# A change to a kernel

A Trainium2 kernel in raw Bass. Each change is traced through the code before it is run; then its result is given, and at the end why.

## The inputs

From the reference program:

~~~python
kernel_name = 'mk_adj_resnorm_d1_adj_1024_81715f'
_drawn_inputs = setup_inputs
def setup_inputs(seed: int = 0):
    np.random.seed(seed)
    _w = jnp.asarray
    def _rec_inputs():
        import jax
        import jax.numpy as jnp
        _gk = jax.random.key(seed)
        x = -0.0002422 + 1 * jax.random.normal(jax.random.fold_in(_gk, 1), (128, 64, 1024), jnp.float32)
        _a = jax.random.bernoulli(jax.random.fold_in(_gk, 2), 0.0625, (128, 64, 64))
        _a = jnp.logical_or(_a, jnp.swapaxes(_a, -1, -2))
        _a = jnp.logical_or(_a, jnp.eye(64, dtype=bool))
        adj = _a.astype(jnp.int32)
        return x, adj
    x, adj = _rec_inputs()
    def _L0_gnn_setup():
        import jax, jax.numpy as jnp
        import numpy as np
        IN_DIM = 1024
        OUT_DIM = 1024
        BATCH = 256
        NUM_OBJS = 100
        key = jax.random.key(seed)
        k1, k2, k3, k4, k5 = jax.random.split(key, 5)
        stdv = 1.0 / np.sqrt(OUT_DIM)
        feature = jax.random.normal(k1, (BATCH, NUM_OBJS, IN_DIM), dtype=jnp.float32)
        graph = jax.random.randint(k2, (BATCH, NUM_OBJS, NUM_OBJS), 0, 2, dtype=jnp.int32)
        weight = jax.random.uniform(k3, (IN_DIM, OUT_DIM), dtype=jnp.float32, minval=-stdv, maxval=stdv)
        wq = jax.random.uniform(k4, (IN_DIM, OUT_DIM), dtype=jnp.float32, minval=-stdv, maxval=stdv)
        wk = jax.random.uniform(k5, (IN_DIM, OUT_DIM), dtype=jnp.float32, minval=-stdv, maxval=stdv)
        return {'feature': feature, 'graph': graph, 'weight': weight, 'wq': wq, 'wk': wk}
    _L0_gnn_all = _L0_gnn_setup()
    _L0_gnn_in = {k: v for k, v in _L0_gnn_all.items() if k in ('weight', 'wq', 'wk', )}
    del _L0_gnn_all
    return {
        "x": x,
        "adj": adj,
        "L0_gnn_weight": _L0_gnn_in["weight"],
        "L0_gnn_wq": _L0_gnn_in["wq"],
        "L0_gnn_wk": _L0_gnn_in["wk"],
    }
def setup_inputs(seed=0):
    import zlib
    import numpy as np
    out = dict(_drawn_inputs(seed))
    spreads = {}
    factors = {}
    for name, (base, spread) in spreads.items():
        noise = np.random.default_rng([zlib.crc32(name.encode()), seed]).standard_normal(out[name].shape)
        drawn = base * np.exp(spread * noise) if base else spread * noise
        out[name] = jnp.asarray(drawn.astype(out[name].dtype))
    for name, factor in factors.items():
        out[name] = (out[name] * factor).astype(out[name].dtype)
    return out
~~~

## The kernel

This version passes the check below.

~~~python
import concourse.bass as bass
from concourse import mybir
from contextlib import ExitStack
P = 128
D = 1024
NODES = 64
ROWS = 8192
TILES = 4
GROUPS = ROWS // (TILES * P)
C = D // P
H = 512
EPS = 1e-5
BYTES = 4
def graph_attention_resnorm(nc: bass.Bass, x, x_t, adj_t, w_v, wq_t, wk_t, out):
    f32 = mybir.dt.float32
    f32r = mybir.dt.float32r
    i32 = mybir.dt.int32
    ALU = mybir.AluOpType
    ACT = mybir.ActivationFunctionType
    X = mybir.AxisListType.X
    ctx = ExitStack()
    with ctx:
        top = [(nc.sbuf_base + 31) // 32 * 32]
        def place(name, shape, dtype, at=None):
            size = BYTES
            for n in shape[1:]:
                size *= n
            offset = top[0] if at is None else at
            if at is None:
                top[0] += (size + 31) // 32 * 32
            return nc.alloc_sbuf_tensor_at(name, shape, dtype, offset=offset)
        KIB = 1024
        a0 = top[0]
        raw_wq = place("raw_wq", [P, 2, C, H], f32)
        raw_wk = place("raw_wk", [P, C, D], f32)
        m_hi = place("m_hi", [P, C, D], f32r, a0)
        m_lo = place("m_lo", [P, C, D], f32r, a0 + 32 * KIB)
        b0 = top[0]
        wk_hi = place("wk_hi", [P, C, D], f32r)
        wk_lo = place("wk_lo", [P, C, D], f32r)
        wv_hi = place("wv_hi", [P, C, D], f32r, b0)
        wv_lo = place("wv_lo", [P, C, D], f32r, b0 + 32 * KIB)
        c0 = top[0]
        wq_hi = place("wq_hi", [P, 2, C, H], f32r)
        wq_lo = place("wq_lo", [P, 2, C, H], f32r)
        xt_hi = place("xt_hi", [P, C, TILES * P], f32r, c0)
        yt = place("yt", [P, 2, TILES, 2, P], f32r, c0 + 16 * KIB)
        rows_a = place("rows_a", [P, D], f32, c0 + 24 * KIB)
        rows_b = place("rows_b", [P, D], f32, c0 + 28 * KIB)
        xt_lo = place("xt_lo", [P, C, TILES * P], f32r, c0 + 32 * KIB)
        v_split = place("v_split", [P, 2, 2, D], f32r, c0 + 48 * KIB)
        landing = place("landing", [P, 2, 4, P], f32)
        rows_c = place("rows_c", [P, D], f32)
        attn = place("attn", [P, TILES, 2, 2, NODES], f32r)
        gathered = place("gathered", [P, 2, D], f32)
        adj_int = place("adj_int", [P, TILES, NODES], i32)
        edge = place("edge", [P, TILES, NODES], f32)
        score = place("score", [P, TILES, NODES], f32)
        peak = place("peak", [P, TILES], f32)
        total = place("total", [P, TILES], f32)
        inv_total = place("inv_total", [P, TILES], f32)
        stats = place("stats", [P, TILES, 2, 6], f32)
        mean_var = place("mean_var", [P, TILES, 2], f32)
        var_eps = place("var_eps", [P, TILES], f32)
        rstd = place("rstd", [P, TILES], f32)
        minus_half = place("minus_half", [P, 1], f32)
        assert top[0] <= nc.sbuf_usable_end, (top[0], nc.sbuf_usable_end)
        ROWS_OF = [0, 1, 0, 2]
        rows = [rows_a, rows_b, rows_c]
        psum = ctx.enter_context(nc.psum_tensor("psum", [P, 8, H], f32))
        proj = [psum[:, 0, :], psum[:, 1, :]]
        score_sum = psum[:, 2:4, :].rearrange("p b (t n) -> p (b t) n", t=2)
        attended = [psum[:, 4 + 2 * b:6 + 2 * b, :].rearrange("p h n -> p (h n)") for b in range(2)]
        GRAPHS = [slice(0, NODES), slice(NODES, 2 * NODES)]
        def sem(name):
            return ctx.enter_context(nc.semaphore(name))
        raw_w_loaded = [sem(f"raw_w_loaded{n}") for n in range(4 * C)]
        w_hi_split, w_lo_split = sem("w_hi_split"), sem("w_lo_split")
        m_done, m_hi_ready, m_lo_ready = sem("m_done"), sem("m_hi_ready"), sem("m_lo_ready")
        landed = [sem(f"landed{n}") for n in range(2)]
        land_hi_split, land_lo_split = sem("land_hi_split"), sem("land_lo_split")
        y_done, y_hi_ready, y_lo_ready = sem("y_done"), sem("y_hi_ready"), sem("y_lo_ready")
        scores_done = sem("scores_done")
        xt_front_free = sem("xt_front_free")
        v_done, v_hi_ready, v_lo_ready = sem("v_done"), sem("v_hi_ready"), sem("v_lo_ready")
        attn_hi_ready, attn_ready = sem("attn_hi_ready"), sem("attn_ready")
        attended_done, gathered_ready = sem("attended_done"), sem("gathered_ready")
        residual_added = sem("residual_added")
        adj_loaded, edge_ready = sem("adj_loaded"), sem("edge_ready")
        scores_read = sem("scores_read")
        shifted, exp_done, softmax_step = sem("shifted"), sem("exp_done"), sem("softmax_step")
        stats_done, aggregated, var_ready = sem("stats_done"), sem("aggregated"), sem("var_ready")
        half_set, rstd_ready, normed = sem("half_set"), sem("rstd_ready"), sem("normed")
        rows_loaded = [sem(f"rows_loaded{n}") for n in range(3)]
        rows_stored = [sem(f"rows_stored{n}") for n in range(3)]
        def wait(eng, semaphore, count):
            if not isinstance(count, int) or count > 0:
                eng.wait_ge(semaphore, count)
        X0, W0 = 0, 2 * TILES
        X_PARTS = 2 * TILES
        def x_part(g, t, part):
            if isinstance(g, int) and g == 0:
                return X0 + 2 * t + part
            return g * X_PARTS + (2 * C + 2 * t + part)
        def rows_uses(g, t):
            return g * 2 + t // 2 if ROWS_OF[t] == 0 else g
        def land_count(g, t, part):
            if isinstance(g, int):
                return 16 * (x_part(g, t, part) // 2 + 1)
            return g * (16 * X_PARTS // 2) + 16 * (C + t + 1)
        def m_item(k):
            return 4 * (k // 8) + k % 4, k % 8 // 4
        W_PARTS = []
        for d in range(C):
            W_PARTS.append((raw_wq[:, 0, d, :], wq_hi[:, 0, d, :], wq_lo[:, 0, d, :], wq_t[0, d]))
            for h in range(2):
                o = slice(h * H, h * H + H)
                W_PARTS.append((raw_wk[:, d, o], wk_hi[:, d, o], wk_lo[:, d, o], wk_t[d, :, o]))
        for d in range(C):
            W_PARTS.append((raw_wq[:, 1, d, :], wq_hi[:, 1, d, :], wq_lo[:, 1, d, :], wq_t[1, d]))
        def every_group(eng, body):
            body(0, False, True)
            with eng.Fori(1, GROUPS - 1) as g:
                body(g, True, True)
            body(GROUPS - 1, True, False)
        block = ctx.enter_context(nc.Block())
        @block.sync
        def _(sp):
            def land(item, source):
                wait(sp, land_lo_split, item - 1)
                sp.dma_start(landing[:, item % 2, :, :].rearrange("p c n -> p (c n)"), source)\
                  .then_inc(landed[item % 2], 16)
            def land_x(g, t):
                for part in range(2):
                    wait(sp, land_lo_split, x_part(g, t, part) - 1)
                    sp.dma_start(landing[:, part, :, :], x_t[g, t, part]).then_inc(landed[part], 16)
            def load_rows(g, t):
                b = ROWS_OF[t]
                wait(sp, rows_stored[b], rows_uses(g, t) * 16)
                sp.dma_start(rows[b][:, :], x[g, t]).then_inc(rows_loaded[b], 16)
            def store_rows(g, t):
                b = ROWS_OF[t]
                wait(sp, normed, g * TILES + (t + 1))
                sp.dma_start(out[g, t], rows[b][:, :]).then_inc(rows_stored[b], 16)
            for n, (raw, _, _, source) in enumerate(W_PARTS):
                sp.dma_start(raw, source).then_inc(raw_w_loaded[n], 16)
            sp.dma_start(adj_int[:, :, :], adj_t[0]).then_inc(adj_loaded, 16)
            for t in range(TILES):
                land_x(0, t)
            for h in range(2):
                for c in range(C):
                    land(W0 + h * C + c, w_v[h, c])
            sp.wait_ge(m_done, 2 * C)
            def group(g, before, more):
                if more:
                    land_x(g + 1, 0)
                if before:
                    store_rows(g - 1, 2)
                    store_rows(g - 1, 3)
                for t in (0, 1, 3):
                    load_rows(g, t)
                if more:
                    land_x(g + 1, 1)
                    land_x(g + 1, 2)
                store_rows(g, 0)
                load_rows(g, 2)
                if more:
                    land_x(g + 1, 3)
                    sp.wait_ge(edge_ready, g + 1)
                    sp.dma_start(adj_int[:, :, :], adj_t[g + 1]).then_inc(adj_loaded, 16)
                store_rows(g, 1)
            every_group(sp, group)
            store_rows(GROUPS - 1, 2)
            store_rows(GROUPS - 1, 3)
            for b in range(3):
                sp.wait_ge(rows_stored[b], 16 * GROUPS * ROWS_OF.count(b))
        @block.tensor
        def _(pe):
            def passes(dst, left, right, first, last):
                nc.tensor.matmul(dst, left[0], right[0], start=first, stop=False)
                nc.tensor.matmul(dst, left[0], right[1], start=False, stop=False)
                return nc.tensor.matmul(dst, left[1], right[0], start=False, stop=last)
            def m_passes(k, d):
                i, h = m_item(k)
                q = slice(i % 4 * P, i % 4 * P + P)
                return passes(psum[:, k % 8, :], (wq_hi[:, i // 4, d, q], wq_lo[:, i // 4, d, q]),
                              (wk_hi[:, d, h * H:(h + 1) * H], wk_lo[:, d, h * H:(h + 1) * H]), d == 0, d == C - 1)
            for d in range(C):
                for k in range(8):
                    if k % 4 == 0:
                        pe.wait_ge(w_lo_split, 3 * d + 2 + k // 4)
                    last = m_passes(k, d)
                    if d == C - 1:
                        last.then_inc(m_done, 1)
            for k in range(8, 16):
                pe.wait_ge(m_lo_ready, k - 7)
                if k == 8:
                    pe.wait_ge(w_lo_split, 4 * C)
                for d in range(C):
                    last = m_passes(k, d)
                last.then_inc(m_done, 1)
            def y(g, oc):
                if oc < 2:
                    wait(pe, v_lo_ready, g * 8 + (oc - 1))
                else:
                    pe.wait_ge(y_lo_ready, g * 8 + (oc - 1))
                if isinstance(g, int) and g == 0 and oc in (0, 4):
                    pe.wait_ge(m_lo_ready, 12 if oc == 0 else 16)
                for c in range(C):
                    if oc == 0 and c % 4 == 0:
                        pe.wait_ge(land_lo_split, x_part(g, TILES - 1, c // 4) + 1)
                    o = slice(oc * P, oc * P + P)
                    last = passes(proj[oc % 2], (m_hi[:, c, o], m_lo[:, c, o]), (xt_hi[:, c, :], xt_lo[:, c, :]),
                                  c == 0, c == C - 1)
                last.then_inc(y_done, 1)
            def scores(g, oc):
                if oc == 0:
                    wait(pe, scores_read, g * 1)
                pe.wait_ge(y_lo_ready, g * 8 + (oc + 1))
                for t in range(TILES):
                    r = slice(t * P, t * P + P)
                    y_both = yt[:, oc % 2, t, :, :].rearrange("p s n -> p (s n)")
                    nc.tensor.matmul(score_sum[:, t, :], xt_hi[:, oc, r], y_both,
                                     start=(oc == 0 and t % 2 == 0), stop=False, skip_group_check=True)
                    last = nc.tensor.matmul(score_sum[:, t, :], xt_lo[:, oc, r], y_both,
                                            start=False, stop=(oc == C - 1 and t % 2 == 1), skip_group_check=True)
                last.then_inc(scores_done, 1)
            def v(g, t, h):
                if t == 0:
                    pe.wait_ge(y_lo_ready, g * 8 + (7 + h))
                else:
                    pe.wait_ge(v_lo_ready, g * 8 + (2 * t + h - 1))
                if isinstance(g, int) and g == 0 and t == 0:
                    pe.wait_ge(land_lo_split, W0 + C * (h + 1))
                r, o = slice(t * P, t * P + P), slice(h * H, h * H + H)
                for c in range(C):
                    last = passes(proj[h], (xt_hi[:, c, r], xt_lo[:, c, r]), (wv_hi[:, c, o], wv_lo[:, c, o]),
                                  c == 0, c == C - 1)
                    if h == 1 and c == 3:
                        last.then_inc(xt_front_free, 1)
                last.then_inc(v_done, 1)
            def attend(g, t):
                wait(pe, gathered_ready, g * 16 + 4 * t)
                if t == 0:
                    pe.wait_ge(attn_ready, g + 1)
                for h in range(2):
                    o = slice(h * H, h * H + H)
                    pe.wait_ge(v_lo_ready, g * 8 + (2 * t + h + 1))
                    for b in range(2):
                        last = nc.tensor.matmul(attended[b][:, o], attn[:, t, b, :, :].rearrange("p s n -> p (s n)"),
                                                v_split[:, t % 2, b, o], start=True, stop=True)
                    last.then_inc(attended_done, 1)
            def group(g, before, more):
                y(g, 0)
                y(g, 1)
                if before:
                    attend(g - 1, TILES - 1)
                scores(g, 0)
                for oc in range(2, C):
                    y(g, oc)
                    scores(g, oc - 1)
                v(g, 0, 0)
                scores(g, C - 1)
                v(g, 0, 1)
                for t in range(1, TILES):
                    v(g, t, 0)
                    if not more and t == TILES - 1:
                        attend(g, t - 1)
                        v(g, t, 1)
                    else:
                        v(g, t, 1)
                        attend(g, t - 1)
            every_group(pe, group)
            attend(GROUPS - 1, TILES - 1)
        @block.scalar
        def _(act):
            def high(dst, src):
                return nc.scalar.activation(dst, src, ACT.Copy)
            def m_high(k):
                i, h = m_item(k)
                act.wait_ge(m_done, k + 1)
                high(m_hi[:, i, h * H:(h + 1) * H], psum[:, k % 8, :]).then_inc(m_hi_ready, 1)
            def x_high(g, t, part):
                act.wait_ge(landed[part], land_count(g, t, part))
                high(xt_hi[:, 4 * part:4 * part + 4, t * P:t * P + P], landing[:, part, :, :])\
                    .then_inc(land_hi_split, 1)
            for n, (raw, w_hi, _, _) in enumerate(W_PARTS):
                act.wait_ge(raw_w_loaded[n], 16)
                high(w_hi, raw).then_inc(w_hi_split, 1)
            for k in range(8):
                m_high(k)
            for k in range(8, 16):
                x_high(0, (k - 8) // 2, k % 2)
                m_high(k)
            def wv_high(n):
                item = W0 + n
                act.wait_ge(landed[item % 2], 16 * (item // 2 + 1))
                high(wv_hi[:, n % C, n // C * H:(n // C + 1) * H],
                     landing[:, item % 2, :, :].rearrange("p c n -> p (c n)")).then_inc(land_hi_split, 1)
            def v_high(g, t, h):
                act.wait_ge(v_done, g * 8 + (2 * t + h + 1))
                if h == 0:
                    wait(act, attended_done, g * 8 + (2 * t - 2))
                for b, rows_b in enumerate(GRAPHS):
                    high(v_split[rows_b, t % 2, b, h * H:(h + 1) * H], proj[h][rows_b, :]).then_inc(v_hi_ready, 1)
            def gather(g, t):
                for h in range(2):
                    act.wait_ge(attended_done, g * 8 + (2 * t + h + 1))
                    o = slice(h * H, h * H + H)
                    for part in range(2):
                        wait(act, residual_added, g * 16 + (4 * t + 2 * h + part - 3))
                        for b in range(2):
                            last = nc.scalar.activation(gathered[GRAPHS[b], part, o], attended[b][GRAPHS[part], o],
                                                        ACT.Copy)
                        last.then_inc(gathered_ready, 1)
            def group(g, before, more):
                for oc in range(C):
                    act.wait_ge(y_done, g * 8 + (oc + 1))
                    wait(act, scores_done, g * 8 + (oc - 1))
                    high(yt[:, oc % 2, :, 0, :], proj[oc % 2].rearrange("p (t n) -> p t n", t=TILES))\
                        .then_inc(y_hi_ready, 1)
                    if not before:
                        wv_high(2 * oc)
                        wv_high(2 * oc + 1)
                    elif oc == 1:
                        gather(g - 1, TILES - 1)
                for t in range(TILES):
                    v_high(g, t, 0)
                    if more:
                        act.wait_ge(xt_front_free, g * TILES + (t + 1))
                        x_high(g + 1, t, 0)
                        act.wait_ge(v_done, g * 8 + (2 * t + 2))
                        x_high(g + 1, t, 1)
                    if not more and t == TILES - 1:
                        gather(g, t - 1)
                    v_high(g, t, 1)
                    if t == 0:
                        act.wait_ge(shifted, g + 1)
                        nc.scalar.activation(score[:, :, :], score[:, :, :], ACT.Exp).then_inc(exp_done, 1)
                    elif more or t < TILES - 1:
                        gather(g, t - 1)
            every_group(act, group)
            gather(GROUPS - 1, TILES - 1)
        @block.vector
        def _(dve):
            def low(dst, src, hi):
                return nc.vector.tensor_tensor(dst, src, hi.bitcast(f32), ALU.subtract)
            def m_low(k):
                i, h = m_item(k)
                o = slice(h * H, h * H + H)
                dve.wait_ge(m_hi_ready, k + 1)
                low(m_lo[:, i, o], psum[:, k % 8, :], m_hi[:, i, o]).then_inc(m_lo_ready, 1)
            def x_low(g, t, part):
                dve.wait_ge(land_hi_split, x_part(g, t, part) + 1)
                c, r = slice(4 * part, 4 * part + 4), slice(t * P, t * P + P)
                low(xt_lo[:, c, r], landing[:, part, :, :], xt_hi[:, c, r]).then_inc(land_lo_split, 1)
            for n, (raw, w_hi, w_lo, _) in enumerate(W_PARTS):
                dve.wait_ge(w_hi_split, n + 1)
                low(w_lo, raw, w_hi).then_inc(w_lo_split, 1)
            for k in range(8):
                m_low(k)
            for k in range(8, 16):
                x_low(0, (k - 8) // 2, k % 2)
                m_low(k)
            def wv_low(n):
                item = W0 + n
                o = slice(n // C * H, (n // C + 1) * H)
                dve.wait_ge(land_hi_split, item + 1)
                low(wv_lo[:, n % C, o], landing[:, item % 2, :, :].rearrange("p c n -> p (c n)"), wv_hi[:, n % C, o])\
                    .then_inc(land_lo_split, 1)
            def v_low(g, t, h):
                o = slice(h * H, h * H + H)
                for b in range(2):
                    dve.wait_ge(v_hi_ready, g * 16 + (4 * t + 2 * h + b + 1))
                    last = low(v_split[GRAPHS[1 - b], t % 2, b, o], proj[h][GRAPHS[b], :],
                               v_split[GRAPHS[b], t % 2, b, o])
                last.then_inc(v_lo_ready, 1)
            STEPS = 6
            def wide(column):
                return column.unsqueeze(2).to_broadcast([P, TILES, NODES])
            def step(g, n):
                dve.wait_ge(softmax_step, g * STEPS + n)
            def softmax_shift(g):
                dve.wait_ge(adj_loaded, g * 16 + 16)
                nc.vector.tensor_scalar(edge[:, :, :], adj_int[:, :, :], 0.0, None, ALU.not_equal)\
                    .then_inc(edge_ready, 1)
                dve.wait_ge(scores_done, g * 8 + 8)
                for s in GRAPHS:
                    last = nc.vector.tensor_copy(score[s, :, :], score_sum[s, :, P + s.start:P + s.stop])
                last.then_inc(softmax_step, 1)
                step(g, 1)
                for s in GRAPHS:
                    last = nc.vector.tensor_tensor(score[s, :, :], score_sum[s, :, s], score[s, :, :], ALU.add)
                last.then_inc(scores_read, 1)
                dve.wait_ge(scores_read, g + 1)
                dve.wait_ge(edge_ready, g + 1)
                flat = score[:, :, :].rearrange("p t n -> p (t n)")
                nc.vector.scalar_tensor_tensor(flat, flat, 0.0, edge[:, :, :].rearrange("p t n -> p (t n)"),
                                               ALU.max, ALU.mult).then_inc(softmax_step, 1)
                step(g, 2)
                nc.vector.reduce_max(peak[:, :], score[:, :, :], X).then_inc(softmax_step, 1)
                step(g, 3)
                nc.vector.tensor_tensor(score[:, :, :], score[:, :, :], wide(peak[:, :]), ALU.subtract)\
                    .then_inc(shifted, 1)
            def softmax_finish(g):
                dve.wait_ge(exp_done, g + 1)
                nc.vector.reduce_sum(total[:, :], score[:, :, :], X).then_inc(softmax_step, 1)
                step(g, 4)
                nc.vector.reciprocal(inv_total[:, :], total[:, :]).then_inc(softmax_step, 1)
                step(g, 5)
                nc.vector.tensor_tensor(score[:, :, :], score[:, :, :], wide(inv_total[:, :]), ALU.mult)\
                    .then_inc(softmax_step, 1)
                step(g, 6)
                wait(dve, attended_done, g * 8)
                for b in range(2):
                    for half in (b, 1 - b):
                        last = nc.vector.tensor_copy(attn[GRAPHS[half], :, b, 0, :], score[GRAPHS[b], :, :])
                last.then_inc(attn_hi_ready, 1)
                dve.wait_ge(attn_hi_ready, g + 1)
                for b in range(2):
                    for half in range(2):
                        last = low(attn[GRAPHS[half], :, b, 1, :], score[GRAPHS[b], :, :], attn[GRAPHS[b], :, b, 0, :])
                last.then_inc(attn_ready, 1)
            def residual(g, t):
                b = ROWS_OF[t]
                dve.wait_ge(rows_loaded[b], rows_uses(g, t) * 16 + 16)
                for h in range(2):
                    o = slice(h * H, h * H + H)
                    for part in range(2):
                        n = 4 * t + 2 * h + part + 1
                        dve.wait_ge(gathered_ready, g * 16 + n)
                        if part:
                            dve.wait_ge(residual_added, g * 16 + (n - 1))
                        nc.vector.tensor_tensor(rows[b][:, o], gathered[:, part, o], rows[b][:, o], ALU.add)\
                            .then_inc(residual_added, 1)
                    dve.wait_ge(residual_added, g * 16 + n)
                    nc.vector.bn_stats(stats[:, t, h, :], rows[b][:, o]).then_inc(stats_done, 2)
                dve.wait_ge(w_lo_split, 4 * C)
                dve.wait_ge(stats_done, g * 16 + n)
                nc.vector.bn_aggr(mean_var[:, t, :], stats[:, t, :, :].rearrange("p h s -> p (h s)"))\
                    .then_inc(aggregated, 1)
                dve.wait_ge(aggregated, g * TILES + (t + 1))
                nc.vector.tensor_scalar(var_eps[:, t:t + 1], mean_var[:, t, 1:2], EPS, None, ALU.add)\
                    .then_inc(var_ready, 1)
            def normalise(g, t):
                dve.wait_ge(rstd_ready, g * TILES + (t + 1))
                r = rows[ROWS_OF[t]]
                nc.vector.tensor_scalar(r[:, :], r[:, :], mean_var[:, t, 0:1], rstd[:, t:t + 1],
                                        ALU.subtract, ALU.mult).then_inc(normed, 1)
            def group(g, before, more):
                for oc in range(C):
                    dve.wait_ge(y_hi_ready, g * 8 + (oc + 1))
                    low(yt[:, oc % 2, :, 1, :], proj[oc % 2].rearrange("p (t n) -> p t n", t=TILES),
                        yt[:, oc % 2, :, 0, :]).then_inc(y_lo_ready, 1)
                    if not before:
                        wv_low(2 * oc)
                        wv_low(2 * oc + 1)
                    elif oc == 0:
                        normalise(g - 1, 2)
                    elif oc == 1:
                        residual(g - 1, 3)
                    elif oc == 2:
                        normalise(g - 1, 3)
                for t in range(TILES):
                    v_low(g, t, 0)
                    if t == 0:
                        softmax_shift(g)
                    if t >= 2:
                        normalise(g, t - 2)
                    if more:
                        x_low(g + 1, t, 0)
                        x_low(g + 1, t, 1)
                    early = not more and t == TILES - 1
                    if early:
                        residual(g, t - 1)
                    v_low(g, t, 1)
                    if t == 0:
                        softmax_finish(g)
                    elif not early:
                        residual(g, t - 1)
            every_group(dve, group)
            normalise(GROUPS - 1, 2)
            residual(GROUPS - 1, 3)
            normalise(GROUPS - 1, 3)
        @block.gpsimd
        def _(pool):
            nc.gpsimd.memset(minus_half[:, :], -0.5).then_inc(half_set, 1)
            pool.wait_ge(half_set, 1)
            def group(g, before, more):
                for t in range(TILES):
                    pool.wait_ge(var_ready, g * TILES + (t + 1))
                    nc.gpsimd.tensor_tensor(rstd[:, t:t + 1], var_eps[:, t:t + 1], minus_half[:, :], ALU.pow)\
                        .then_inc(rstd_ready, 1)
            every_group(pool, group)
def kernel(x, adj, L0_gnn_weight, L0_gnn_wq, L0_gnn_wk):
    import numpy as np
    import concourse.bacc as bacc
    from concourse.bass_utils import run_bass_kernel_spmd
    x = np.asarray(x)
    shape = x.shape
    x = np.ascontiguousarray(x).reshape(GROUPS, TILES, P, D)
    x_t = x.reshape(GROUPS, TILES, P, 2, 4, P).transpose(0, 1, 3, 5, 4, 2)
    adj_t = np.asarray(adj).reshape(GROUPS, TILES, 2, NODES, NODES).transpose(0, 2, 4, 1, 3)
    adj_t = adj_t.reshape(GROUPS, P, TILES, NODES)
    w_v = np.asarray(L0_gnn_weight).reshape(C, P, 2, H).transpose(2, 0, 1, 3)
    wq_t = np.asarray(L0_gnn_wq).T.reshape(C, P, 2, H).transpose(2, 0, 1, 3)
    wk_t = np.asarray(L0_gnn_wk).T.reshape(C, P, D)
    nc = bacc.Bacc("TRN2", target_bir_lowering=False, num_devices=1,
                   dynamic_dma_scratch_size=4096)
    arrays, args = {}, []
    for name, a in (("x", x), ("x_t", x_t), ("adj_t", adj_t), ("w_v", w_v), ("wq_t", wq_t), ("wk_t", wk_t)):
        a = np.ascontiguousarray(a)
        arrays[name] = a
        args.append(nc.dram_tensor(name, a.shape, mybir.dt.from_np(a.dtype), kind="ExternalInput").ap())
    out = nc.dram_tensor("out", (GROUPS, TILES, P, D), mybir.dt.float32, kind="ExternalOutput").ap()
    graph_attention_resnorm(nc, *args, out)
    got = run_bass_kernel_spmd(nc, [arrays], core_ids=[0])
    return got.results[0]["out"].reshape(shape)
~~~

## The check

Each version is built for the chip and then run in the instruction-level simulator with its race detector on. The run must end, and the outputs must be finite and agree with the reference within bounds. A version can fail by a data race, a semaphore race, a deadlock, NaN or inf, wrong values, a read of memory that it has not written, or a refusal by the build. The simulator fills memory that was never written with NaN and refuses most reads of bytes that still belong to an earlier tile.

## Change 1, to the kernel above

~~~diff
--- before.py
+++ after.py
@@ -43,11 +43,11 @@
         c0 = top[0]
         wq_hi = place("wq_hi", [P, 2, C, H], f32r)
         wq_lo = place("wq_lo", [P, 2, C, H], f32r)
-        xt_hi = place("xt_hi", [P, C, TILES * P], f32r, c0)
-        yt = place("yt", [P, 2, TILES, 2, P], f32r, c0 + 16 * KIB)
-        rows_a = place("rows_a", [P, D], f32, c0 + 24 * KIB)
-        rows_b = place("rows_b", [P, D], f32, c0 + 28 * KIB)
-        xt_lo = place("xt_lo", [P, C, TILES * P], f32r, c0 + 32 * KIB)
+        xt = place("xt", [P, 2, C, TILES * P], f32r, c0)
+        xt_hi, xt_lo = xt[:, 0, :, :], xt[:, 1, :, :]
+        yt = place("yt", [P, 2, TILES, 2, 2, NODES], f32r, c0 + 32 * KIB)
+        rows_a = place("rows_a", [P, D], f32, c0 + 40 * KIB)
+        rows_b = place("rows_b", [P, D], f32, c0 + 44 * KIB)
         v_split = place("v_split", [P, 2, 2, D], f32r, c0 + 48 * KIB)
         landing = place("landing", [P, 2, 4, P], f32)
         rows_c = place("rows_c", [P, D], f32)
@@ -56,6 +56,7 @@
         adj_int = place("adj_int", [P, TILES, NODES], i32)
         edge = place("edge", [P, TILES, NODES], f32)
         score = place("score", [P, TILES, NODES], f32)
+        score_far = place("score_far", [P, TILES, NODES], f32)
         peak = place("peak", [P, TILES], f32)
         total = place("total", [P, TILES], f32)
         inv_total = place("inv_total", [P, TILES], f32)
@@ -69,7 +70,7 @@
         rows = [rows_a, rows_b, rows_c]
         psum = ctx.enter_context(nc.psum_tensor("psum", [P, 8, H], f32))
         proj = [psum[:, 0, :], psum[:, 1, :]]
-        score_sum = psum[:, 2:4, :].rearrange("p b (t n) -> p (b t) n", t=2)
+        score_sum = psum[:, 2:4, :].rearrange("p k (t b s n) -> p (k t) b s n", t=2, b=2, s=2)
         attended = [psum[:, 4 + 2 * b:6 + 2 * b, :].rearrange("p h n -> p (h n)") for b in range(2)]
         GRAPHS = [slice(0, NODES), slice(NODES, 2 * NODES)]
         def sem(name):
@@ -218,12 +219,14 @@
                     wait(pe, scores_read, g * 1)
                 pe.wait_ge(y_lo_ready, g * 8 + (oc + 1))
                 for t in range(TILES):
-                    r = slice(t * P, t * P + P)
-                    y_both = yt[:, oc % 2, t, :, :].rearrange("p s n -> p (s n)")
-                    nc.tensor.matmul(score_sum[:, t, :], xt_hi[:, oc, r], y_both,
-                                     start=(oc == 0 and t % 2 == 0), stop=False, skip_group_check=True)
-                    last = nc.tensor.matmul(score_sum[:, t, :], xt_lo[:, oc, r], y_both,
-                                            start=False, stop=(oc == C - 1 and t % 2 == 1), skip_group_check=True)
+                    for b in range(2):
+                        r = slice(t * P + b * NODES, t * P + (b + 1) * NODES)
+                        last = nc.tensor.matmul(score_sum[:, t, b, :, :].rearrange("p s n -> p (s n)"),
+                                                xt[:, :, oc, r],
+                                                yt[:, oc % 2, t, b, :, :].rearrange("p s n -> p (s n)"),
+                                                start=(oc == 0 and t % 2 == 0 and b == 0),
+                                                stop=(oc == C - 1 and t % 2 == 1 and b == 1),
+                                                skip_group_check=True)
                 last.then_inc(scores_done, 1)
             def v(g, t, h):
                 if t == 0:
@@ -317,8 +320,8 @@
                 for oc in range(C):
                     act.wait_ge(y_done, g * 8 + (oc + 1))
                     wait(act, scores_done, g * 8 + (oc - 1))
-                    high(yt[:, oc % 2, :, 0, :], proj[oc % 2].rearrange("p (t n) -> p t n", t=TILES))\
-                        .then_inc(y_hi_ready, 1)
+                    high(yt[:, oc % 2, :, :, 0, :].rearrange("p t b n -> p (t b) n"),
+                         proj[oc % 2].rearrange("p (t n) -> p t n", n=NODES)).then_inc(y_hi_ready, 1)
                     if not before:
                         wv_high(2 * oc)
                         wv_high(2 * oc + 1)
@@ -375,7 +378,7 @@
                     last = low(v_split[GRAPHS[1 - b], t % 2, b, o], proj[h][GRAPHS[b], :],
                                v_split[GRAPHS[b], t % 2, b, o])
                 last.then_inc(v_lo_ready, 1)
-            STEPS = 6
+            STEPS = 7
             def wide(column):
                 return column.unsqueeze(2).to_broadcast([P, TILES, NODES])
             def step(g, n):
@@ -385,32 +388,41 @@
                 nc.vector.tensor_scalar(edge[:, :, :], adj_int[:, :, :], 0.0, None, ALU.not_equal)\
                     .then_inc(edge_ready, 1)
                 dve.wait_ge(scores_done, g * 8 + 8)
-                for s in GRAPHS:
-                    last = nc.vector.tensor_copy(score[s, :, :], score_sum[s, :, P + s.start:P + s.stop])
+                for b in range(2):
+                    far = GRAPHS[1 - b]
+                    nc.vector.tensor_copy(score[GRAPHS[b], :, :], score_sum[far, :, b, 0, :])
+                    last = nc.vector.tensor_copy(score_far[GRAPHS[b], :, :], score_sum[far, :, b, 1, :])
                 last.then_inc(softmax_step, 1)
                 step(g, 1)
-                for s in GRAPHS:
-                    last = nc.vector.tensor_tensor(score[s, :, :], score_sum[s, :, s], score[s, :, :], ALU.add)
-                last.then_inc(scores_read, 1)
+                for s in range(2):
+                    into = (score, score_far)[s]
+                    for b in range(2):
+                        near = GRAPHS[b]
+                        last = nc.vector.tensor_tensor(into[near, :, :], score_sum[near, :, b, s, :],
+                                                       into[near, :, :], ALU.add)
+                last.then_inc(softmax_step, 1)
+                step(g, 2)
+                nc.vector.tensor_tensor(score[:, :, :], score[:, :, :], score_far[:, :, :], ALU.add)\
+                    .then_inc(scores_read, 1)
                 dve.wait_ge(scores_read, g + 1)
                 dve.wait_ge(edge_ready, g + 1)
                 flat = score[:, :, :].rearrange("p t n -> p (t n)")
                 nc.vector.scalar_tensor_tensor(flat, flat, 0.0, edge[:, :, :].rearrange("p t n -> p (t n)"),
                                                ALU.max, ALU.mult).then_inc(softmax_step, 1)
-                step(g, 2)
+                step(g, 3)
                 nc.vector.reduce_max(peak[:, :], score[:, :, :], X).then_inc(softmax_step, 1)
-                step(g, 3)
+                step(g, 4)
                 nc.vector.tensor_tensor(score[:, :, :], score[:, :, :], wide(peak[:, :]), ALU.subtract)\
                     .then_inc(shifted, 1)
             def softmax_finish(g):
                 dve.wait_ge(exp_done, g + 1)
                 nc.vector.reduce_sum(total[:, :], score[:, :, :], X).then_inc(softmax_step, 1)
-                step(g, 4)
+                step(g, 5)
                 nc.vector.reciprocal(inv_total[:, :], total[:, :]).then_inc(softmax_step, 1)
-                step(g, 5)
+                step(g, 6)
                 nc.vector.tensor_tensor(score[:, :, :], score[:, :, :], wide(inv_total[:, :]), ALU.mult)\
                     .then_inc(softmax_step, 1)
-                step(g, 6)
+                step(g, 7)
                 wait(dve, attended_done, g * 8)
                 for b in range(2):
                     for half in (b, 1 - b):
@@ -450,8 +462,9 @@
             def group(g, before, more):
                 for oc in range(C):
                     dve.wait_ge(y_hi_ready, g * 8 + (oc + 1))
-                    low(yt[:, oc % 2, :, 1, :], proj[oc % 2].rearrange("p (t n) -> p t n", t=TILES),
-                        yt[:, oc % 2, :, 0, :]).then_inc(y_lo_ready, 1)
+                    low(yt[:, oc % 2, :, :, 1, :].rearrange("p t b n -> p (t b) n"),
+                        proj[oc % 2].rearrange("p (t n) -> p t n", n=NODES),
+                        yt[:, oc % 2, :, :, 0, :].rearrange("p t b n -> p (t b) n")).then_inc(y_lo_ready, 1)
                     if not before:
                         wv_low(2 * oc)
                         wv_low(2 * oc + 1)
~~~

### Trace

1. Hunks in order.
- Placement: `xt_hi` and `xt_lo` become halves of one `xt` at `c0`. `yt` moves to `c0 + 32 * KIB` with shape [P, 2, 4, 2, 2, 64], and `rows_a`/`rows_b` move to +40 and +44 KiB.
- New `score_far`, [P, 4, 64] f32.
- `score_sum`: a 5-D view (tile, graph b, split s, node) of PSUM banks 2 and 3.
- `scores`: one matmul per tile and graph, with stationary `xt[:, :, oc, r]` and 128 output columns.
- ACT `high` and DVE `low` of `yt`: new index order.
- `STEPS` 6 to 7; the softmax sums four quarters using `score_far`, and later step numbers move up by one.

2. Space. In bytes per partition: `raw_wq` 32768, `raw_wk` 32768, `wk_hi` and `wk_lo` 65536, `wq_hi` and `wq_lo` 65536, `landing` 4096, `rows_c` 4096, `attn` 4096, `gathered` 8192. These sum to 217088. `adj_int`, `edge`, `score` and `score_far` add 4096, giving 221184. The small ones are `stats` 192 and seven slots of 32, 416 in all, giving 221600. The Trainium skill gives 224 KiB active. With the 4096-byte scratch set in `kernel`, 225280 bytes remain before whatever `nc.sbuf_base` holds. The slack is 3680 bytes less that base, whose value is not printed. Nothing printed makes the assert fail.

3. Sizes inside the c0 region. `xt` is 2·8·512·4 = 32 KiB: the hi half is at 0..16 KiB, the lo half at 16..32 KiB. `yt` is 2·4·2·2·64·4 = 8 KiB at 32..40. `rows_a` is at 40..44, `rows_b` at 44..48 and `v_split` at 48..64. The new names do not overlap one another.

4. What lay there before. `wq_hi` is 32 KiB at 0..32: `wq_hi[:, 0]` at 0..16 and `wq_hi[:, 1]` at 16..32. `wq_lo[:, 0]` is at 32..48 and `wq_lo[:, 1]` at 48..64. Before the change `xt_lo` sat on `wq_lo[:, 0]`; now it sits on `wq_hi[:, 1]`. Which M items still read `wq_hi[:, 1]` when `xt_lo` is first written?

5. PE side. `m_item(k)` returns `4 * (k // 8) + k % 4`, so k = 0..7 give i = 0..3, with `wq_hi[:, 0]`. For k = 8..15, i = 4..7, and `m_passes` reads `wq_hi[:, 1, d, q]` for d = 0..7. For k = 8, q is 0..127; for k = 12, i = 4 and h = 1, so it reads the same q again. In bytes that is c0 + 16 KiB + d·2048 + 0..511.

6. DVE side. After `for k in range(8): m_low(k)`, the loop `for k in range(8, 16): x_low(0, (k - 8) // 2, k % 2)` begins with x_low(0, 0, 0). It writes `xt_lo[:, 0:4, 0:128]`, which is c0 + 16 KiB + c·2048 + 0..511 for c = 0..3. Those are exactly the bytes of step 5 for d = 0..3.

7. Does a wait order them? x_low(0, 0, 0) waits `land_hi_split` >= 1, met by x_high(0, 0, 0). That ACT instruction follows m_high(7), which waited `m_done` >= 8. DVE's own m_low(7) waited `m_hi_ready` >= 8. So the write is ordered only after k = 0..7. On PE, k = 8 waits `m_lo_ready` >= 1 and `w_lo_split` >= 32, and k = 12 waits `m_lo_ready` >= 5, met by m_low(4). None needs x_low. No increment of k = 8 (`m_done` 9) is waited on by ACT or DVE before x_low(0, 0, 0): m_high(8) stands after x_high(0, 0, 0). The write and the read are unordered in both directions.

8. Middle and last trips. At loop k = 12, x_low(0, 2, 0) writes columns 256..383 of c = 0..3. DVE has passed m_low(11), so `m_done` >= 12 is known. PE k = 14 (i = 6, q = 256..383) reads those bytes, needing only `m_lo_ready` >= 7. Unordered again. At loop k = 15, x_low(0, 3, 1) writes columns 384..511 of c = 4..7 after m_low(14), so only `m_done` 15 is known. PE k = 15 (i = 7, q = 384..511) may still be reading. The conflict spans the whole phase.

9. Was this safe before? The old `xt_lo` covered `wq_lo[:, 0]`, read only by k = 0..7, all complete at `m_done` 8. The still-valid overlay of `xt_hi` on `wq_hi[:, 0]` closes by the same chain. The new `xt_lo` overlay does not.

10. Other overlays. `yt` is on `wq_lo[:, 0]`: its first write waits `y_done`, which PE reaches after all sixteen M items, so it closes. `rows_a` and `rows_b` on `wq_lo[:, 0, 4:8]` load after `sp.wait_ge(m_done, 2 * C)`, so they close too. `v_split` is unmoved.

11. Score matmuls. The stationary operand is [128, 2, 64], 128 columns: output partitions 0..63 come from the hi rows and 64..127 from the lo rows. The moving operand `yt[:, oc % 2, t, b]` flattens to 128 columns, hi then lo. Output `score_sum[:, t, b]` is 128 columns; t%2 and b give offsets 0, 128, 256, 384 in bank 2 + t // 2. `start` falls at b = 0 of even t, once per bank. By the Trainium skill's PSUM page, it clears the bits of the bank and quadrants written, and the later disjoint columns overwrite first. All four quadrants are covered at M = 128. This closes.

12. `yt` writers. `p (t b) n` matches 512 columns as 8 groups of 64, and `proj` in node order t, b, n agrees. `low` reads the same arrangement and releases `y_lo_ready`, on which `scores` waits.

13. Softmax. Copies take the far partitions at s = 0 and 1 into `score` and `score_far`, so both are written on all partitions. The adds take the near partitions, one PSUM input each. The third add joins them: four quarters, including lo·lo, which is harmless. Increments of `softmax_step` per group: copies 1, near adds 2, masked multiply 3, max 4, sum 5, reciprocal 6, scale 7. That equals `STEPS = 7`. `scores_read` fires after `step(g, 2)`, hence after the PSUM reads.

14. Weighing. The score arithmetic, bits and counts hold. The moved `xt_lo` does not: `low(xt_lo...)` for group 0 overwrites `wq_hi[:, 1]` while PE items 8..15 read it, with no semaphore between. Wrong M values would likely follow as well, since k = 12 re-reads bytes that DVE can already have replaced, but the race detector meets the unordered pair in the prologue, before any output is compared. The forecast is a data race on SBUF between VectorE's x_low and TensorE's M matmuls.

Verdict before the run: it fails with a data race (chance of passing: 3 in 100).

### Result

The version was refused by the build.

~~~text
AssertionError: matmul: the stationary operand (lhsT) lowers to [[8192, 128], [4096, 2], [1, 64]], which must be a [K, M] pattern with exactly one free dimension (got 3 dims including the partition dim); slice or rearrange lhsT so its free dims merge (the compiler back end: "RHS AP can only have one free dimension")
  line 276, in _: every_group(pe, group)
  line 123, in every_group: body(0, False, True)
  line 261, in group: scores(g, 0)
  line 224, in scores: last = nc.tensor.matmul(score_sum[:, t, b, :, :].rearrange("p s n -> p (s n)"),
~~~

## Trying a fix

The build asks for one free dimension in the stationary operand. `xt[:, :, oc, r]` has two: [4096, 2] steps from the hi half to the lo half (C · TILES · P = 4096 elements), and [1, 64] walks one graph's nodes. They would merge only at a step of 64. That layout would break up the 128-column `xt_hi[:, c, r]` that `v` loads as its own stationary operand. The change's new left operand in `scores` set this off. `yt[:, oc % 2, t, b, :, :]` does merge, so a repair can exchange the operands. The product then puts y's nodes on partitions, so M must be transposed too: exchanging the two weights on the host supplies that and keeps keys on partitions. Steps 4 to 8 also hold: the new `xt_lo` lies on `wq_hi[:, 1]`, still read by items 8 to 15. An `xt` with a 32 KiB step between halves puts it back on `wq_lo[:, 0]`.

~~~diff
--- before.py
+++ after.py
@@ -44,9 +44,9 @@
         wq_hi = place("wq_hi", [P, 2, C, H], f32r)
         wq_lo = place("wq_lo", [P, 2, C, H], f32r)
-        xt = place("xt", [P, 2, C, TILES * P], f32r, c0)
-        xt_hi, xt_lo = xt[:, 0, :, :], xt[:, 1, :, :]
-        yt = place("yt", [P, 2, TILES, 2, 2, NODES], f32r, c0 + 32 * KIB)
-        rows_a = place("rows_a", [P, D], f32, c0 + 40 * KIB)
-        rows_b = place("rows_b", [P, D], f32, c0 + 44 * KIB)
+        xt = place("xt", [P, 2, 2, C, TILES * P], f32r, c0)
+        xt_hi, xt_lo = xt[:, 0, 0, :, :], xt[:, 1, 0, :, :]
+        yt = place("yt", [P, 2, TILES, 2, 2, NODES], f32r, c0 + 16 * KIB)
+        rows_a = place("rows_a", [P, D], f32, c0 + 24 * KIB)
+        rows_b = place("rows_b", [P, D], f32, c0 + 28 * KIB)
         v_split = place("v_split", [P, 2, 2, D], f32r, c0 + 48 * KIB)
         landing = place("landing", [P, 2, 4, P], f32)
@@ -222,7 +222,7 @@
                     for b in range(2):
                         r = slice(t * P + b * NODES, t * P + (b + 1) * NODES)
-                        last = nc.tensor.matmul(score_sum[:, t, b, :, :].rearrange("p s n -> p (s n)"),
-                                                xt[:, :, oc, r],
+                        last = nc.tensor.matmul(score_sum[:, t, b, :, :],
                                                 yt[:, oc % 2, t, b, :, :].rearrange("p s n -> p (s n)"),
+                                                xt[:, :, 0, oc, r],
                                                 start=(oc == 0 and t % 2 == 0 and b == 0),
                                                 stop=(oc == C - 1 and t % 2 == 1 and b == 1),
@@ -517,6 +517,6 @@
     adj_t = adj_t.reshape(GROUPS, P, TILES, NODES)
     w_v = np.asarray(L0_gnn_weight).reshape(C, P, 2, H).transpose(2, 0, 1, 3)
-    wq_t = np.asarray(L0_gnn_wq).T.reshape(C, P, 2, H).transpose(2, 0, 1, 3)
-    wk_t = np.asarray(L0_gnn_wk).T.reshape(C, P, D)
+    wq_t = np.asarray(L0_gnn_wk).T.reshape(C, P, 2, H).transpose(2, 0, 1, 3)
+    wk_t = np.asarray(L0_gnn_wq).T.reshape(C, P, D)
     nc = bacc.Bacc("TRN2", target_bir_lowering=False, num_devices=1,
                    dynamic_dma_scratch_size=4096)
~~~

The stationary operand is now 128 adjacent columns of `yt`; the two-dimensional pattern becomes the moving operand, with 2 · 64 columns and an output of the same shape. Transposing M cancels the exchanged operands, and the softmax still adds all four quarters. `xt` spans 64 KiB but its used halves sit at 0 and 32 KiB, clear of `yt`, the rows and `v_split`. No wait or space total changes. The remaining risks are the moving operand's form and the ScalarE and VectorE code not yet built. Chance of passing: 83 in 100.

The patched version passed the check.

The run confirms that the build accepts merged `yt` as stationary operand and strided `xt` as moving operand, and that values and waits pass; it was not run on a chip. The patch cures the fault for the check and keeps one matmul per tile and graph. It gives up adjacent halves of `xt`, and `wq_t` now holds the key weights. The placement hunk was not tested alone, so no run proves the race.

## Why change 1 failed

The rule that decides the case is that, in a matmul without `perf_mode=DoubleRow`, a stationary operand may keep exactly one free dimension once its dims are merged; it comes from the build's message. Before the change both score matmuls met it: `xt_hi[:, oc, r]` and `xt_lo[:, oc, r]` are each one run of 128 adjacent columns. For the overlay, the rule is that a write over reused bytes must be ordered after their last reader.

On a chip. The build refuses this version, so no program exists and nothing reaches a chip.

The trace in hindsight. Step 11 went wrong. It wrote "The stationary operand is [128, 2, 64], 128 columns" and closed, counting columns without forming the steps, which follow from the printed shape of `xt`. The failing code flattens the moving `yt` and the stationary `attn` in `attend` with `rearrange("p s n -> p (s n)")`, yet leaves `xt[:, :, oc, r]` with two free dims. That was the place to ask whether a stationary operand may keep them.

Step 14 ranked a race first, although a build refusal precedes any simulation. The overlap of steps 4 to 8 follows from the printed offsets and waits, but no run showed it. The patched version does not have it: `xt_lo` starts at 32 KiB again, on `wq_lo[:, 0]`, which only items 0 to 7 read. The space sum and the softmax counts recount correctly.

To carry over. When a change gives a matmul a new stationary operand, write its step and count pairs and check that all free dims merge into one. Do this before tracing races, since the build refuses first.
